# Tail of the fused gated block: splitting the last two experts' outputs into high and low parts, and the order of the final additions

A Trainium2 kernel in raw Bass, reviewed for correctness before it was run.

## The reference

~~~python
import numpy as np
import jax
import jax.numpy as jnp
def _softmax(x, axis=-1):
    return jax.nn.softmax(x, axis=axis)
def _gelu(x):
    return jax.nn.gelu(x, approximate=True)
def _silu(x):
    return jax.nn.silu(x)
def _sigmoid(x):
    return jax.nn.sigmoid(x)
def _layernorm(x, axis=-1, eps=1e-05):
    m = jnp.mean(x, axis=axis, keepdims=True)
    v = jnp.var(x, axis=axis, keepdims=True)
    return (x - m) / jnp.sqrt(v + eps)
def _scatter_add(tgt, idx, src, axis=0):
    return tgt.at[idx].add(src)
def _segment_sum(src, seg, n):
    return jax.ops.segment_sum(src, seg, n)
kernel_name = 'mk_flamingo_gated_d1_seqx_r8_34ac9a'
def setup_inputs(seed: int=0):
    np.random.seed(seed)
    _w = jnp.asarray
    def _rec_inputs():
        import jax
        import jax.numpy as jnp
        _rk = jax.random.key(seed)
        x = 0.0003765 + 1 * jax.random.normal(jax.random.fold_in(_rk, 1), (16, 128, 256), jnp.float32)
        _lenS = 128 - jax.random.randint(jax.random.fold_in(_rk, 7), (16,), 0, max(1, 128 // 4) + 1, jnp.int32)
        _lenS2 = 128 - jax.random.randint(jax.random.fold_in(_rk, 8), (16,), 0, max(1, 128 // 4) + 1, jnp.int32)
        _ctx_2048P = jax.random.normal(jax.random.fold_in(_rk, 11), (16, 16, 256), jnp.float32)
        _ctx_2048c = jax.random.dirichlet(jax.random.fold_in(_rk, 511), 0.3 * jnp.ones((16,), jnp.float32), (16, 128))
        _ctx_2048t = jnp.einsum('bsk,bkd->bsd', _ctx_2048c, _ctx_2048P)
        _ctx_2048t = _ctx_2048t * jax.lax.rsqrt(jnp.mean(jnp.square(_ctx_2048t)) + 1e-12) * 0.953939
        ctx_2048 = -0.000292821 + 1.00034 * (_ctx_2048t + 0.3 * jax.random.normal(jax.random.fold_in(_rk, 611), (16, 128, 256), jnp.float32))
        _g = jax.random.normal(jax.random.fold_in(_rk, 9001), (2, 1), jnp.float32)
        _g = jnp.sign(_g) * jnp.maximum(jnp.abs(_g), 1.0) + (_g == 0) * 1.0
        g_xattn = _g[0]
        g_ffn = _g[1]
        return (x, ctx_2048, g_xattn, g_ffn)
    x, ctx_2048, g_xattn, g_ffn = _rec_inputs()
    def _L0_xattn_setup():
        import jax, jax.numpy as jnp
        import numpy as np
        key = jax.random.key(seed)
        k1, k2, k3, k4, k5 = jax.random.split(key, 5)
        B, D_MODEL, L = (2, 128, 256)
        HEAD_DIM = 8
        H = D_MODEL // HEAD_DIM
        return {'k': jax.random.normal(k1, (B, D_MODEL, L), dtype=jnp.float32), 'v': jax.random.normal(k2, (B, D_MODEL, L), dtype=jnp.float32), 'q': jax.random.normal(k3, (B, D_MODEL, L), dtype=jnp.float32), 'ssm_kernel': jax.random.normal(k4, (H, L), dtype=jnp.float32), 'D': jax.random.normal(k5, (H,), dtype=jnp.float32), 'head_dim': HEAD_DIM}
    _L0_xattn_all = _L0_xattn_setup()
    _L0_xattn_in = {k: v for k, v in _L0_xattn_all.items() if k in ('ssm_kernel', 'D')}
    del _L0_xattn_all
    def _L0_ffn_setup():
        import jax, jax.numpy as jnp
        import numpy as np
        B, S, H = (2, 256, 256)
        E, K, F = (32, 4, 176)
        FS = 704
        EPS = 1e-06
        CAP = 128
        key = jax.random.key(seed)
        ks = jax.random.split(key, 10)
        s = 0.02
        return {'hidden_states': jax.random.normal(ks[0], (B, S, H), jnp.float32), 'w_norm': 1.0 + 0.02 * jax.random.normal(ks[1], (H,), jnp.float32), 'w_router': s * jax.random.normal(ks[2], (H, E), jnp.float32), 'w_gate': s * jax.random.normal(ks[3], (E, H, F), jnp.float32), 'w_up': s * jax.random.normal(ks[4], (E, H, F), jnp.float32), 'w_down': s * jax.random.normal(ks[5], (E, F, H), jnp.float32), 'sw_gate': s * jax.random.normal(ks[6], (H, FS), jnp.float32), 'sw_up': s * jax.random.normal(ks[7], (H, FS), jnp.float32), 'sw_down': s * jax.random.normal(ks[8], (FS, H), jnp.float32), 'w_shared_gate': s * jax.random.normal(ks[9], (H, 1), jnp.float32)}
    _L0_ffn_all = _L0_ffn_setup()
    _L0_ffn_in = {k: v for k, v in _L0_ffn_all.items() if k in ('w_norm', 'w_router', 'w_gate', 'w_up', 'w_down', 'sw_gate', 'sw_up', 'sw_down', 'w_shared_gate')}
    del _L0_ffn_all
    return {'x': x, 'ctx_2048': ctx_2048, 'g_xattn': g_xattn, 'g_ffn': g_ffn, 'L0_xattn_ssm_kernel': _L0_xattn_in['ssm_kernel'], 'L0_xattn_D': _L0_xattn_in['D'], 'L0_ffn_w_norm': _L0_ffn_in['w_norm'], 'L0_ffn_w_router': _L0_ffn_in['w_router'], 'L0_ffn_w_gate': _L0_ffn_in['w_gate'], 'L0_ffn_w_up': _L0_ffn_in['w_up'], 'L0_ffn_w_down': _L0_ffn_in['w_down'], 'L0_ffn_sw_gate': _L0_ffn_in['sw_gate'], 'L0_ffn_sw_up': _L0_ffn_in['sw_up'], 'L0_ffn_sw_down': _L0_ffn_in['sw_down'], 'L0_ffn_w_shared_gate': _L0_ffn_in['w_shared_gate']}
def reference(x, ctx_2048, g_xattn, g_ffn, L0_xattn_ssm_kernel, L0_xattn_D, L0_ffn_w_norm, L0_ffn_w_router, L0_ffn_w_gate, L0_ffn_w_up, L0_ffn_w_down, L0_ffn_sw_gate, L0_ffn_sw_up, L0_ffn_sw_down, L0_ffn_w_shared_gate):
    import jax
    import jax.numpy as jnp
    def _L0_xattn_ref(k, v, q, ssm_kernel, D, head_dim):
        import jax, jax.numpy as jnp
        import numpy as np
        B, HD, L = k.shape
        H = HD // head_dim
        fft_size = 2 * L
        k_ = k.reshape(B, H, head_dim, L)
        v_ = v.reshape(B, H, head_dim, L)
        q_ = q.reshape(B, H, head_dim, L)
        kv = jnp.einsum('bhil,bhjl->bijhl', k_, v_)
        kv_f = jnp.fft.rfft(kv, n=fft_size)
        kernel_f = jnp.fft.rfft(ssm_kernel, n=fft_size)
        y = jnp.fft.irfft(kv_f * kernel_f, n=fft_size)[..., :L]
        out = y + kv * D[None, None, None, :, None]
        out = jnp.einsum('bijhl,bhil->bjhl', out, q_)
        out = jnp.transpose(out, (0, 2, 1, 3)).reshape(B, H * head_dim, L)
        return out.astype(k.dtype)
    def _L0_ffn_ref(hidden_states, w_norm, w_router, w_gate, w_up, w_down, sw_gate, sw_up, sw_down, w_shared_gate):
        import jax, jax.numpy as jnp
        import numpy as np
        B, S, H = (2, 256, 256)
        E, K, F = (32, 4, 176)
        FS = 704
        EPS = 1e-06
        CAP = 128
        inp = hidden_states
        xf = inp.astype(jnp.float32)
        var = jnp.mean(xf * xf, axis=-1, keepdims=True)
        x = (w_norm * (xf * jax.lax.rsqrt(var + EPS))).astype(inp.dtype)
        Bq, Sq, Hq = x.shape
        x = x.reshape(-1, Hq)
        T = Bq * Sq
        logits = x @ w_router
        probs = jax.nn.softmax(logits.astype(jnp.float32), axis=-1)
        w_topk, sel = jax.lax.top_k(probs, K)
        w_topk = w_topk.astype(x.dtype)
        flat_e = sel.reshape(-1)
        order = jnp.argsort(flat_e)
        sorted_e = flat_e[order]
        counts = jnp.zeros((E,), jnp.int32).at[flat_e].add(1)
        starts = jnp.cumsum(counts) - counts
        pos = jnp.arange(T * K) - starts[sorted_e]
        tok = order // K
        valid = pos < CAP
        dest = jnp.where(valid, pos, CAP)
        buf = jnp.zeros((E, CAP + 1, Hq), x.dtype).at[sorted_e, dest].set(x[tok])
        buf = buf[:, :CAP]
        g = jnp.einsum('ech,ehf->ecf', buf, w_gate)
        u = jnp.einsum('ech,ehf->ecf', buf, w_up)
        y = jnp.einsum('ecf,efh->ech', jax.nn.silu(g) * u, w_down)
        wv = w_topk.reshape(-1)[order] * valid.astype(x.dtype)
        gath = y[sorted_e, jnp.minimum(pos, CAP - 1)]
        out = jnp.zeros((T, Hq), x.dtype).at[tok].add(gath * wv[:, None])
        sh = jax.nn.silu(x @ sw_gate) * (x @ sw_up) @ sw_down
        sh = jax.nn.sigmoid(x @ w_shared_gate) * sh
        out = out + sh
        return inp + out.reshape(Bq, Sq, Hq)
    x = x + jnp.tanh(g_xattn[0]) * _L0_xattn_ref(ctx_2048, ctx_2048, _layernorm(x, axis=-1), L0_xattn_ssm_kernel, L0_xattn_D, 8)
    x = x + jnp.tanh(g_ffn[0]) * _L0_ffn_ref(_layernorm(x, axis=-1), L0_ffn_w_norm, L0_ffn_w_router, L0_ffn_w_gate, L0_ffn_w_up, L0_ffn_w_down, L0_ffn_sw_gate, L0_ffn_sw_up, L0_ffn_sw_down, L0_ffn_w_shared_gate)
    return x
_drawn_inputs = setup_inputs
def setup_inputs(seed=0):
    import zlib
    import numpy as np
    out = dict(_drawn_inputs(seed))
    spreads = {}
    factors = {'L0_ffn_w_norm': 8.0,
     'L0_ffn_w_router': 8.0,
     'L0_ffn_w_gate': 8.0,
     'L0_ffn_w_up': 8.0,
     'L0_ffn_w_down': 8.0,
     'L0_ffn_sw_gate': 8.0,
     'L0_ffn_sw_up': 8.0,
     'L0_ffn_sw_down': 8.0,
     'L0_ffn_w_shared_gate': 8.0}
    for name, (base, spread) in spreads.items():
        noise = np.random.default_rng([zlib.crc32(name.encode()), seed]).standard_normal(out[name].shape)
        drawn = base * np.exp(spread * noise) if base else spread * noise
        out[name] = jnp.asarray(drawn.astype(out[name].dtype))
    for name, factor in factors.items():
        out[name] = (out[name] * factor).astype(out[name].dtype)
    return out
~~~

## The kernel before

This version passed the check below.

Parts that the change does not touch are left out, as marked.

~~~python
from contextlib import ExitStack
import concourse.bass as bass
from concourse import mybir
F32 = mybir.dt.float32
F32R = mybir.dt.float32r
BF16 = mybir.dt.bfloat16
U32 = mybir.dt.uint32
ALU = mybir.AluOpType
ACT = mybir.ActivationFunctionType
AX = mybir.AxisListType
P = 128
B, S, L = 16, 128, 256
HD = 8
H = S // HD
G, GB = 4, 4
NP_ = H // 2
E, K, F = 32, 4, 176
FC = F // 2
CAP = 128
FS = 704
NF = FS // P
FR = FS - NF * P
NJ = NF + 1
UNITS = NJ + GB
ROW = L + E + 1
NR = E + 1
ACCR = B * S + CAP
KPAD = 384
KVR = 8
HPART = (2, 2, 4, 8)
NPRE, NW, NX, NO = 5, 16, 8, 8
CLOSE, SOLO, OWN = 23, 28, 2
ADDED = E - OWN
OHN = 512
ONEHOT_AT = 28
LOAD2_AT, LOAD1_AT = 23, 28
ADD2_AT, ADD1_AT = 25, 29
FAR = 1.0e6
LN_EPS, RMS_EPS = 1e-5, 1e-6
UNIT_AT = {(1, 6): 0, (1, 7): 1,
           (2, 0): 2, (2, 1): 3, (2, 2): 4, (2, 3): 5, (2, 4): 6, (2, 5): 7, (2, 6): 8, (2, 7): 9,
           (3, 0): 10, (3, 1): 11, (3, 2): 12, (3, 3): 13, (3, 4): 14, (3, 5): 15, (3, 6): 16, (3, 7): 17}
LATE = 18
TWICE = range(20, 34)
WARM = 6
UNITS_EXPERT = range(34, 40)
UNIT_STEP = {27: (34,), 29: (35, 36, 37), 30: (38, 39)}
def flamingo_block(nc, x, ctx_in, g_xattn, g_ffn, ssm_kernel, ssm_D, w_norm, w_router, w_gate, w_up,
                   w_down, sw_gate, sw_up, sw_down, w_shared_gate, out):
    scratch_k = nc.dram_tensor("taps", [H, KPAD], F32).ap()
    buf = nc.dram_tensor("dispatched", [E * CAP, ROW], F32).ap()
    accs = [nc.dram_tensor(f"expert_sum{i}", [ACCR, L], F32).ap() for i in range(3)]
    with ExitStack() as stack:
        def sb(name, shape, dt=F32):
            return stack.enter_context(nc.sbuf_tensor(name, shape, dt))
        def ps(name, shape):
            return stack.enter_context(nc.psum_tensor(name, shape, F32))
        def sem(name):
            return stack.enter_context(nc.semaphore(name))
# ... lines 60 to 68 left out
        WGU, WD = 2 * 2 * F, 2 * L
        WSLOT = WGU + WD
        c_sizes = [H * L, 2 * NP_ * 16 * HD, 2 * NP_ * 16 * HD, KVR * 16 * 48, 2 * 16 * HD * HD, 2 * 2 * GB * S, GB * L, GB * L]
        e_sizes = [(NW - NPRE) * WSLOT, NX * ROW, NO * L, 2 * F, 2 * F, 2 * 2 * CAP, 2 * 2 * CAP, OHN]
        n_arena = max(sum(c_sizes), sum(e_sizes))
        with nc.sbuf_tensor("arena", [P, n_arena], F32) as arena:
            pass
        arena_sum = sb("arena_sum", [P, B * L])
        onehot = sb("onehot", [P, OWN, B * S], F32R)
        y_split = [sb("y_" + n, [P, OWN, L], F32R) for n in ("low", "high")]
        sb("arena_rest", [P, n_arena - B * L - OWN * B * S - 2 * OWN * L])
        c = parts(arena, c_sizes)
        TT = c[0].rearrange("m (h l) -> m h l", h=H)
# ... lines 82 to 84 left out
        Z = c[4].rearrange("l (a e j i) -> l a e j i", a=2, e=16, j=HD)
# ... lines 86 to 95 left out
        wd = [w[0:FC, WGU:].rearrange("p (c f) -> p c f", c=2) for w in slots]
        xe = c[1].rearrange("p (e r) -> p e r", e=NX)
        ye = c[2].rearrange("p (e l) -> p e l", e=NO)
        sge = c[3].rearrange("p (e f) -> p e f", e=2)
        ae = c[4].rearrange("p (e f) -> p e f", e=2)
        aeT = c[5][0:FC].rearrange("p (e c n) -> p e c n", e=2, c=2)
        xeT = c[6].rearrange("p (e c n) -> p e c n", e=2, c=2)
        iota_t = c[7]
        sums = [w[:, 0:B * L].rearrange("p (b l) -> p b l", l=L) for w in (pre, arena_sum, pre)]
        s_sizes = [2 * 2 * FS, 2 * 2 * FS, NJ * GB * S, 2 * GB * S, 2 * 2 * GB * S, 2 * 2 * GB * S]
        with nc.sbuf_tensor("shared", [P, sum(s_sizes)], F32) as shared:
            pass
        LO, HI = 0, 1
# ... lines 109 to 159 left out
        M = sb("M", [P, GB, E], BF16)
# ... lines 161 to 165 left out
        dsu = sb("dsu", [P, 2, GB * K], U32)
        ide = sb("ide", [P, NO], U32)
        Y = ps("Y", [P, 4, 512])
        pg = ps("pg", [P, 512])
# ... lines 170 to 199 left out
        def at_out(e):
            return pm[0:FC, 0:2 * CAP]
        def y_out(e):
            return (pd[:], Y[:, 3])[e % 2][:, 0:L]
        names = """ker_in k_zero taps_ready taps_out gate_in wr_in wn_in wr_ready sw_in swd_in w_high w_low
# ... lines 205 to 208 left out
            gate_done up_done silu_done act_ready down_done down_used dve pool
            e_tr e_xT e_gu e_silu e_act e_atr e_aT e_y e_yout sum2_used iota_ready onehot_done y_high y_low own_done fin_add""".split()
        s = {n: sem(n) for n in names}
        x_sem = [sem(f"x_in{g}") for g in range(G)]
# ... lines 213 to 216 left out
        wd_sem = [sem(f"down_weights_in{i}") for i in range(NW)]
        xe_sem = [sem(f"xe_in{i}") for i in range(NX)]
        add_sem = [sem(f"added{i}") for i in range(3)]
        FINE = (2, 1, 1)
        fin_sem = [[sem(f"sum{a}_in{i}") for i in range(FINE[a] * G)] for a in range(3)]
        def sum_of(e):
            if e < CLOSE:
# ... lines 224 to 227 left out
        def all_added(a):
            return 16 * sum(sum_of(e) == a for e in range(ADDED))
        def load_x(eng, g):
            eng.dma_start(x_sb[:, GB * g:GB * g + GB, :],
# ... lines 232 to 236 left out
        def _(sp):
# ... lines 238 to 289 left out
            def load_xe(e):
                sp.dma_start(xe[:, e % NX, :], buf[e * CAP:(e + 1) * CAP, :]).then_inc(xe_sem[e % NX], 16)
            for t in range(G):
                sp.wait_ge(disp_sem[t], 16 * GB * K)
            for e in range(NX):
                load_xe(e)
            def load_sum(a, i):
                if i == 0:
                    sp.wait_ge(add_sem[a], all_added(a))
                if a == 2:
                    sp.wait_ge(s["e_y"], LOAD2_AT + i)
                elif a == 1 and i == 0:
                    sp.wait_ge(s["e_y"], LOAD1_AT)
                elif i == 0:
                    sp.wait_ge(s["sum2_used"], 1)
                n = FINE[a] * G
                rows_ = B * S // n
                sp.dma_start(sums[a][:, i * B // n:(i + 1) * B // n], accs[a][i * rows_:(i + 1) * rows_, :].rearrange("(b p) l -> p b l", p=P)
                             ).then_inc(fin_sem[a][i], 16)
            PACE = [7 * j // 4 for j in range(E - NW)]
            for e in range(E):
                for j in range(E - NW):
                    if PACE[j] == e:
                        sp.wait_ge(s["e_y"], e + 1)
                        weights(j + NW)
                if e + NX < E:
                    sp.wait_ge(s["e_yout"], e + 1)
                    load_xe(e + NX)
                if LOAD2_AT <= e < LOAD2_AT + G:
                    load_sum(2, e - LOAD2_AT)
# ... lines 320 to 326 left out
        def _(pool):
# ... lines 328 to 370 left out
            def xn_low(t, c):
                pool.wait_ge(s["xnT_high"], 2 * t + c + 1)
                pool.tensor_tensor(xnT[LO][:, t % 2, c], xnT_f[:, c], f32(xnT[HI][:, t % 2, c]), ALU.subtract
                                   ).then_inc(s["xnT_low"], 1)
            query_pow(0)
# ... lines 376 to 393 left out
            for c in range(2):
                pool.wait_ge(s["w_high"], c + 1)
                for h in range(4):
                    cols = slice(h * FS // 2, (h + 1) * FS // 2)
                    ins = pool.tensor_tensor(swgu[LO][:, c, cols], swgu_raw[:, c, cols], f32(swgu[HI][:, c, cols]), ALU.subtract)
                ins.then_inc(s["w_low"], 1)
            for g in range(1, G):
# ... lines 401 to 430 left out
            pool.wait_ge(s["acc_init"], 48)
            for e in range(ADDED):
                a = sum_of(e)
                pool.wait_ge(s["e_yout"], e + 1)
                if adds_before(e):
                    pool.wait_ge(add_sem[a], adds_before(e))
                pool.indirect_dma_start(accs[a], bass.IndirectOffsetOnAxis(ap=ide[:, e % NO:e % NO + 1], axis=0),
                                        ye[:, e % NO, :], None, compute_op=ALU.add, bounds_check=last_row
                                        ).then_inc(add_sem[a], 16)
        @block.scalar
        def _(act_e):
# ... lines 442 to 444 left out
            def k_evac(g, b):
# ... lines 446 to 448 left out
                act_e.activation(kT[:, g % 2].rearrange("m p (c b h) i -> m c p b (h i)", c=2, b=GB)[:, :, :, b],
                                 k_bank(g, b)[:, 0:2 * P].rearrange("m (c p r) -> m c p r", c=2, p=NP_), ACT.Copy
                                 ).then_inc(s["k_evac"], 1)
            def q_evac(g, b):
# ... lines 453 to 455 left out
                act_e.activation(qT[:, g % 2].rearrange("m p (h c b) i -> m c (p h) b i", c=2, b=GB)[:, :, :, b],
                                 q_bank(g, b)[:, 0:2 * P].rearrange("m (c h i) -> m c h i", c=2, i=HD), ACT.Copy
                                 ).then_inc(s["q_evac"], 1)
            def query(g, b):
                act_e.wait_ge(s["nbq_ready"], g)
                act_e.wait_ge(s["q_tr"], GB * (g - 1) + b + 1)
                act_e.activation(q_st[:, b].rearrange("p (c l) -> p c l", c=2)[:, :, ::-1],
                                 x_sb[:, GB * g + b].rearrange("p (c l) -> p c l", c=2), ACT.Identity,
                                 bias=nbq[:, g % 2, b:b + 1], scale=rqs[:, g % 2, b:b + 1]).then_inc(s["q_ready"], 1)
            n_own = [0]
            def own(ins):
# ... lines 467 to 469 left out
            def q_stats(g):
# ... lines 471 to 473 left out
                for b in range(GB):
                    ins = act_e.activation(q_st[:, b], x_sb[:, GB * g + b], ACT.Copy, accum_out=qsum[:, b:b + 1])
                own(ins)
                own(act_e.activation(nmq[:], qsum[:], ACT.Copy, scale=-1.0 / L))
            def q_squares(g):
                for b in range(GB):
                    ins = act_e.activation(q_st[:, b], x_sb[:, GB * g + b], ACT.Square, bias=nmq[:, b:b + 1], accum_out=qss[:, b:b + 1])
                own(ins)
                act_e.activation(vq[:], qss[:], ACT.Copy, scale=1.0 / L, bias=LN_EPS).then_inc(s["stats_ready"], 1)
            def q_coef(g):
                act_e.wait_ge(s["rq_ready"], g + 1)
                act_e.activation(rqs[:, g % 2], rq[:], ACT.Copy)
                for b in range(GB):
                    ins = act_e.activation(nbq[:, g % 2, b:b + 1], nmq[:, b:b + 1], ACT.Copy, scale=rq[:, b:b + 1])
                ins.then_inc(s["nbq_ready"], 1)
            def token_coef(t):
                act_e.wait_ge(s["powed"], t + 1)
                act_e.activation(ba[:], rs[:, 0], ACT.Copy, scale=tg[:, 1:2])
                own(act_e.activation(nm[:], mv[:, :, 0], ACT.Copy, scale=-1.0))
                for b in range(GB):
                    act_e.activation(bb[:, b:b + 1], nm[:, b:b + 1], ACT.Copy, scale=ba[:, b:b + 1])
                act_e.activation(ba1[:], ba[:], ACT.Copy, bias=1.0).then_inc(s["coef_ready"], 1)
            def silu(n):
                gs, j = n // UNITS, n % UNITS
# ... lines 498 to 508 left out
            def token_rows(t):
# ... lines 510 to 514 left out
                for b in range(GB):
                    act_e.activation(rows[:, t % 2, b, 0:L], x_sb[:, GB * t + b], ACT.Identity,
                                           bias=nb1[:, b:b + 1], scale=rs[:, 1, b:b + 1])
                act_e.activation(rows[:, t % 2, :, L + E], tok[:, GB * t:GB * t + GB], ACT.Copy).then_inc(s["xn_ready"], 1)
            def xn_evac(t, c):
                act_e.wait_ge(s["xn_tr"], 2 * t + c + 1)
                if t:
                    act_e.wait_ge(s["lg_done"], t)
                    act_e.wait_ge(s["xnT_low"], 2 * t)
                act_e.activation(xnT_f[:, c], late_bank(t, c)[:], ACT.Copy, scale=wn[:, c:c + 1]).then_inc(s["xnT_f"], 1)
            def xn_high(t, c):
                act_e.wait_ge(s["xnT_f"], 2 * t + c + 1)
                if t >= 2:
                    act_e.wait_ge(s["gate_done"], NJ * (t - 1))
                act_e.activation(xnT[HI][:, t % 2, c], xnT_f[:, c], ACT.Copy).then_inc(s["xnT_high"], 1)
            def lg_copy(t):
                act_e.wait_ge(s["lg_done"], t + 1)
                if t:
                    act_e.wait_ge(s["topk_ready"], t)
                    act_e.wait_ge(s["ix_done"], t)
                act_e.activation(lg[:], pm[:, 0:GB * NR].rearrange("p (b n) -> p b n", b=GB), ACT.Copy).then_inc(s["lg_ready"], 1)
            def exps(t):
                act_e.wait_ge(s["topk_ready"], t + 1)
                act_e.activation(nmx[:], mx[:, :, 0], ACT.Copy, scale=-1.0).then_inc(s["nmx_ready"], 1)
                act_e.wait_ge(s["nmx_ready"], t + 1)
                for b in range(GB):
                    act_e.activation(ex[:, b, :], lg[:, b, 0:E], ACT.Exp, bias=nmx[:, b:b + 1], accum_out=esum[:, b:b + 1])
                own(act_e.activation(ez[:], lg[:, :, E], ACT.Exp, scale=-1.0))
                act_e.activation(ez[:], ez[:], ACT.Copy, bias=1.0).then_inc(s["exp_done"], 1)
            def base_rows(t):
                act_e.wait_ge(s["coef_ready"], t + 1)
                act_e.wait_ge(s["xn_ready"], t + 1)
                for b in range(GB):
                    xb = x_sb[:, GB * t + b]
                    ins = act_e.activation(xb, xb, ACT.Identity, bias=bb[:, b:b + 1], scale=ba1[:, b:b + 1])
                ins.then_inc(s["base_ready"], 1)
            for b in range(GB):
# ... lines 552 to 561 left out
            act_e.wait_ge(s["wr_in"], 32)
            act_e.activation(wr[:, :, E], wsg[:], ACT.Copy).then_inc(s["wr_ready"], 1)
            act_e.wait_ge(s["wn_in"], 16)
            q_stats(2)
            q_squares(2)
            act_e.wait_ge(s["sw_in"], 64)
            for c in range(2):
                act_e.activation(swgu[HI][:, c], swgu_raw[:, c], ACT.Copy).then_inc(s["w_high"], 1)
            q_coef(2)
            query(2, 0)
# ... lines 572 to 587 left out
                        for c in range(2):
                            xn_high(t, c)
                    if p == 6 and g + 2 < G:
                        q_stats(g + 2)
                    if p == 7 and g + 2 < G:
                        q_squares(g + 2)
                        q_coef(g + 2)
                        query(g + 2, 0)
                    if p == 4:
                        lg_copy(t)
                        if (g, p) in UNIT_AT:
                            silu(UNIT_AT[g, p])
                        if g > 1:
                            exps(t)
                    if p == 5:
                        token_coef(t)
                        base_rows(t)
                        if g == 1:
                            exps(t)
            t = G - 1
            token_rows(t)
            silu(LATE + 2)
            silu(LATE + 3)
            xn_evac(t, 0)
            xn_evac(t, 1)
            for c in range(2):
                xn_high(t, c)
            lg_copy(t)
            silu(LATE + 4)
            exps(t)
            silu(LATE + 5)
            token_coef(t)
            silu(LATE + 6)
            silu(LATE + 7)
            base_rows(t)
            for n in range(LATE + 8, UNITS_EXPERT[0]):
                silu(n)
            def e_xT(e):
                act_e.wait_ge(s["e_tr"], e + 1)
                if e >= 2:
                    act_e.wait_ge(s["e_gu"], e - 1)
                for c in range(2):
                    ins = act_e.activation(xeT[:, e % 2, c, :], xt_out(e)[:, c * P:(c + 1) * P], ACT.Copy, scale=wn[:, c:c + 1])
                ins.then_inc(s["e_xT"], 1)
            def e_silu(e):
                act_e.wait_ge(s["e_gu"], e + 1)
                if e >= 2:
                    act_e.wait_ge(s["e_act"], e - 1)
                act_e.activation(sge[:, e % 2, :], gu_out(e)[:, 0:F], ACT.Silu).then_inc(s["e_silu"], 1)
            def y_high(e):
                act_e.wait_ge(s["e_yout"], e + 1)
                act_e.activation(y_split[HI][:, e - ADDED], ye[:, e % NO, :], ACT.Copy).then_inc(s["y_high"], 1)
            e_xT(0)
            e_xT(1)
            for e in range(E):
                e_silu(e)
                if e + 2 < E:
                    e_xT(e + 2)
                for m in UNIT_STEP.get(e - 1, ()):
                    silu(m)
                if e >= ADDED + 2:
                    y_high(e - 2)
            y_high(E - 2)
            y_high(E - 1)
            for i in range(2 * G):
                act_e.wait_ge(s["fin_add"], i + 1)
                act_e.dma_start(out[2 * i:2 * i + 2].rearrange("b s l -> s b l"), x_sb[:, 2 * i:2 * i + 2, :]).then_inc(s["out_done"], 16)
        @block.vector
        def _(dve):
            n = [0]
            def mark(ins):
                n[0] += 1
                ins.then_inc(s["dve"], 1)
                return n[0]
            def after(k):
                dve.wait_ge(s["dve"], k)
            def link(ins):
                after(mark(ins))
            def x_tile(g, b):
                return x_sb[:, GB * g + b]
            dve.wait_ge(s["ker_in"], 32)
            link(dve.tensor_copy(kp[:, 0:L], k_raw[:, ::-1]))
            dve.wait_ge(s["k_zero"], 1)
            dve.tensor_tensor(kp[:, L - 1:L], kp[:, L - 1:L], d_sb[:], ALU.add).then_inc(s["taps_ready"], 1)
            def q_stats(g):
                dve.wait_ge(x_sem[g], 16)
                for b in range(GB):
                    ins = dve.bn_stats(st6[:, b, :], x_tile(g, b))
                link(ins)
                for b in range(GB):
                    ins = dve.bn_aggr(mvq[:, b, :], st6[:, b, :])
                link(ins)
                if g:
                    dve.wait_ge(s["rq_ready"], g)
                dve.tensor_scalar(vq[:], mvq[:, :, 1], LN_EPS, None, ALU.add).then_inc(s["stats_ready"], 1)
            def q_coef(g):
                dve.wait_ge(s["rq_ready"], g + 1)
                dve.tensor_copy(rqs[:, g % 2], rq[:])
                dve.scalar_tensor_tensor(out=nbq[:, g % 2], in0=mvq[:, :, 0], scalar=-1.0, in1=rq[:], op0=ALU.mult, op1=ALU.mult
                                         ).then_inc(s["nbq_ready"], 1)
            q_stats(0)
            dve.wait_ge(s["rq_ready"], 1)
# ... lines 690 to 711 left out
            def reduce(g, p):
# ... lines 713 to 716 left out
                dve.tensor_reduce(oT[:, g % 2, :, 2 * HD * p:2 * HD * (p + 1)].rearrange("l e (a j) -> l a e j", a=2),
                                  Z[:, p % 2].rearrange("l (a e) j t -> l a e j t", a=2), AX.X, ALU.add).then_inc(s["o_ready"], 1)
            def use(n):
                gs, j = n // UNITS, n % UNITS
# ... lines 721 to 729 left out
                else:
# ... lines 731 to 733 left out
                    dve.scalar_tensor_tensor(out=x_tile(gs, b), in0=down_out(n), scalar=sgf[:, gs, b:b + 1], in1=x_tile(gs, b),
                                             op0=ALU.mult, op1=ALU.add).then_inc(s["down_used"], 1)
            x1_mark, sgf_mark = {}, {}
            def x1(t, half):
# ... lines 738 to 741 left out
                for i in range(2):
                    xt = x_tile(t, 2 * half + i).rearrange("p (c l) -> p c l", c=2)
                    ins = dve.scalar_tensor_tensor(out=xt, in0=o[:, i, :, ::-1], scalar=tg[:, 0:1], in1=xt,
                                                   op0=ALU.mult, op1=ALU.add)
                ins.then_inc(s["x1_half"], 1)
            def token_stats(t):
                dve.wait_ge(s["x1_half"], 2 * t + 2)
                for b in range(GB):
                    ins = dve.bn_stats(sx6[:, b, :], x_tile(t, b))
                x1_mark[t] = mark(ins)
            def token_vars(t):
                after(x1_mark[t])
# ... lines 754 to 758 left out
                if t:
                    dve.wait_ge(s["powed"], t)
                dve.tensor_scalar(vs[:, 1], mv[:, :, 1], 1.0 + RMS_EPS, RMS_EPS * LN_EPS, ALU.mult, ALU.add)
                dve.tensor_scalar(vs[:, 0], mv[:, :, 1], LN_EPS, None, ALU.add).then_inc(s["x1_ready"], 1)
            def token_shift(t):
                dve.wait_ge(s["powed"], t + 1)
# ... lines 765 to 785 left out
            def top_masks(t):
                if t:
                    dve.wait_ge(s["rank_done"], t)
                with nc.allow_low_precision(reason="sums of zeros and at most one 1"):
                    dve.tensor_reduce(M[:], oh[:].rearrange("p b k e -> p b e k"), AX.X, ALU.add).then_inc(s["m_ready"], 1)
            def token_gates(t):
                dve.wait_ge(s["exp_done"], t + 1)
                if t >= 2:
                    dve.wait_ge(disp_sem[t - 2], 16 * GB * K)
                k = mark(dve.reciprocal(esum[:], esum[:]))
                j = mark(dve.reciprocal(ez[:], ez[:]))
                after(k)
                dve.scalar_tensor_tensor(out=rows[:, t % 2, :, L:L + E], in0=ex[:], scalar=tg[:, 1:2],
                                         in1=esum[:].rearrange("p (b e) -> p b e", e=1).broadcast_to([P, GB, E]),
                                         op0=ALU.mult, op1=ALU.mult).then_inc(s["rows_ready"], 1)
                after(j)
                sgf_mark[t] = mark(dve.tensor_scalar(sgf[:, t], ez[:], tg[:, 1:2], None, ALU.mult))
            def token_ranks(t):
                dve.wait_ge(s["rank_done"], t + 1)
                first = carry[:].rearrange("p (b e) -> p b e", b=1).broadcast_to([P, GB, E])
                link(dve.tensor_tensor(rk[:], pm[:, 0:GB * E].rearrange("p (b e) -> p b e", b=GB), first, ALU.add))
                link(dve.tensor_tensor(ge[:], rk[:], limit[:].rearrange("p (b e) -> p b e", b=1).broadcast_to([P, GB, E]), ALU.is_ge))
                dve.tensor_tensor(carry[:], carry[:], pm[:, GB * E:(GB + 1) * E], ALU.add).then_inc(s["rank_used"], 1)
            def token_slots(t):
                link(dve.scalar_tensor_tensor(out=rk[:], in0=ge[:], scalar=FAR, in1=rk[:], op0=ALU.mult, op1=ALU.add))
                link(dve.tensor_tensor(pk[:], oh[:], rk[:].rearrange("p b (k e) -> p b k e", k=1).broadcast_to([P, GB, K, E]), ALU.mult))
                link(dve.tensor_reduce(dst[:], pk[:], AX.X, ALU.add))
                if t >= 2:
                    dve.wait_ge(disp_sem[t - 2], 16 * GB * K)
# ... lines 815 to 876 left out
            def e_aT(e):
                dve.wait_ge(s["e_atr"], e + 1)
                if e >= 2:
                    dve.wait_ge(s["e_y"], e - 1)
                dve.tensor_copy(aeT[:, e % 2], at_out(e).rearrange("f (c n) -> f c n", c=2)).then_inc(s["e_aT"], 1)
            def e_yout(e):
                if e >= NO:
                    dve.wait_ge(add_sem[sum_of(e - NO)], adds_before(e - NO) + 16)
                dve.wait_ge(s["e_y"], e + 1)
                if e < ADDED:
                    dve.tensor_copy(ide[:, e % NO:e % NO + 1], xe[:, e % NX, ROW - 1:ROW])
                dve.tensor_scalar(ye[:, e % NO, :], y_out(e), xe[:, e % NX, L + e:L + e + 1], None, ALU.mult
                                  ).then_inc(s["e_yout"], 1)
            def onehot_part(i, k):
                if i == 0 and k == 0:
                    dve.wait_ge(s["iota_ready"], 1)
                if k == 0:
                    dve.wait_ge(s["e_y"], ONEHOT_AT)
                    dve.wait_ge(xe_sem[(ADDED + i) % NX], 16 * ((ADDED + i) // NX) + 16)
                ins = dve.tensor_scalar(onehot[:, i, k * OHN:(k + 1) * OHN], iota_t, xe[:, (ADDED + i) % NX, ROW - 1:ROW], -1.0 * k * OHN,
                                        ALU.subtract, ALU.is_equal)
                if k == 3:
                    ins.then_inc(s["onehot_done"], 1)
            def y_low(e):
                dve.wait_ge(s["y_high"], e - ADDED + 1)
                dve.tensor_tensor(y_split[LO][:, e - ADDED], ye[:, e % NO, :], f32(y_split[HI][:, e - ADDED]), ALU.subtract
                                  ).then_inc(s["y_low"], 1)
            def x_pair(i):
                return x_sb[:, 2 * i:2 * i + 2, :]
            downs = [0]
            def add_sum(a, i):
                dve.wait_ge(fin_sem[a][i], 16)
                dve.wait_ge(s["base_ready"], G)
                dve.wait_ge(s["down_used"], downs[0])
                group = x_sb[:, GB * i:GB * i + GB, :]
                link(dve.tensor_tensor(group, group, sums[a][:, GB * i:GB * i + GB], ALU.add))
            for m in range(UNITS_EXPERT[0]):
                downs[0] += m % UNITS >= NJ
            e_act(0)
            e_act(1)
            e_aT(0)
            for e in range(E):
                if e + 2 < E:
                    e_act(e + 2)
                if e + 1 < E:
                    e_aT(e + 1)
                if e > ADDED:
                    y_low(e - 1)
                e_yout(e)
                if e == ADD1_AT + 1:
                    add_sum(1, G - 2)
                    add_sum(1, G - 1)
                for m in UNIT_STEP.get(e, ()):
                    use(m)
                    downs[0] += m % UNITS >= NJ
                    if m == 36:
                        add_sum(1, 0)
                        add_sum(1, 1)
                if ADD2_AT <= e < ADD2_AT + G:
                    add_sum(2, e - ADD2_AT)
                    if e == ADD2_AT + G - 1:
                        dve.sem_inc(s["sum2_used"], 1)
                for k in range(4 * OWN):
                    if ONEHOT_AT + k // 4 == e:
                        onehot_part(k // 4, k % 4)
            y_low(E - 1)
            dve.wait_ge(s["down_used"], GB * G)
            two = {}
            def add_own(i):
                dve.wait_ge(s["own_done"], i + 1)
                after(two[i])
                dve.tensor_tensor(x_pair(i), x_pair(i), own_out(i).rearrange("p (b l) -> p b l", b=2), ALU.add).then_inc(s["fin_add"], 1)
            for i in range(2 * G):
                dve.wait_ge(fin_sem[0][i], 16)
                two[i] = mark(dve.tensor_tensor(x_pair(i), x_pair(i), sums[0][:, 2 * i:2 * i + 2], ALU.add))
                if i:
                    add_own(i - 1)
            add_own(2 * G - 1)
        @block.tensor
        def _(pe):
            def k_tr(g, b):
                pe.wait_ge(ctx_sem[b], 16 * (g + 1))
                if g:
                    pe.wait_ge(s["q_evac"], GB * g + b)
                for c in range(2):
                    ins = pe.transpose(k_bank(g, b)[:, c * P:(c + 1) * P], ctx_st[:, b, c * P:(c + 1) * P], ident[:])
                ins.then_inc(s["k_tr"], 1)
            def q_tr(g, b):
                pe.wait_ge(s["q_ready"], GB * g + b + 1)
                for c in range(2):
                    ins = pe.transpose(q_bank(g, b)[:, c * P:(c + 1) * P], q_st[:, b, c * P:(c + 1) * P], ident[:])
                ins.then_inc(s["q_tr"], 1)
            def conv(g, p):
                k = NP_ * g + p
                pe.wait_ge(s["kv_ready"], k + 1)
                if k >= 2:
                    pe.wait_ge(s["y_used"], k - 1)
                else:
                    pe.wait_ge(s["q_evac"], 2 * k + 2)
                for hh in range(2):
                    h = 2 * p + hh
                    for i in range(len(HPART)):
                        if g == 0 and h == sum(HPART[:i]):
                            pe.wait_ge(hankel_sem[i], 16)
                    yv = Y[:, 2 * (p % 2) + hh, :].rearrange("l (c b n) -> l c b n", c=2, b=GB)[:, :, :, 0:48]
                    kvv = kv[:, p % KVR].rearrange("m (c b h) n -> m c b h n", c=2, b=GB)[:, :, :, hh]
                    pe.matmul(yv[:, 0], TT[:, h, P:L], kvv[:, 0], start=True, stop=True)
                    pe.matmul(yv[:, 1], TT[:, h, 0:P], kvv[:, 0], start=True, stop=False)
                    ins = pe.matmul(yv[:, 1], TT[:, h, P:L], kvv[:, 1], start=False, stop=True)
                ins.then_inc(s["conv_done"], 1)
            PARTS = ((HI, HI), (HI, LO), (LO, HI))
            def split_product(out_, gs, col):
                n = len(PARTS) * 2
                for k in range(n):
                    c = k // len(PARTS)
                    a, b = PARTS[k % len(PARTS)]
                    ins = pe.matmul(out_, swgu[a][:, c, col:col + P], xnT[b][:, gs % 2, c, :], start=(k == 0), stop=(k == n - 1))
                return ins
            def gate(gs, j):
                n, k = UNITS * gs + j, NJ * gs + j
                if j == 0:
                    pe.wait_ge(s["w_low"], 2)
                    pe.wait_ge(s["xnT_low"], 2 * gs + 2)
                    if gs and n not in TWICE:
                        pe.wait_ge(s["down_used"], GB * gs)
                if n == TWICE[0]:
                    pe.wait_ge(s["y_used"], NP_ * G)
# ... lines 1004 to 1135 left out
            def x_tr(e):
                pe.wait_ge(xe_sem[e % NX], 16 * (e // NX) + 16)
                if e == 0:
                    pe.wait_ge(s["act_ready"], NJ * (G - 1) + 1)
                if e:
                    pe.wait_ge(s["e_xT"], e)
                for c in range(2):
                    ins = pe.transpose(xt_out(e)[:, c * P:(c + 1) * P], xe[:, e % NX, c:L:2], ident[:])
                ins.then_inc(s["e_tr"], 1)
            def gate_up_e(e):
                pe.wait_ge(gu_sem[e % NW], 32 * (e // NW) + 32)
                pe.wait_ge(s["e_xT"], e + 1)
                if e == 0:
                    pe.wait_ge(s["act_ready"], NJ * (G - 1) + 3)
                if e >= 2:
                    pe.wait_ge(s["e_act"], e - 1)
                for c in range(2):
                    ins = pe.matmul(gu_out(e), xeT[:, e % 2, c, :], wgu[e % NW][:, :, c, :], start=(c == 0), stop=(c == 1))
                ins.then_inc(s["e_gu"], 1)
            def a_tr(e):
                pe.wait_ge(s["e_act"], e + 1)
                if e == 0:
                    pe.wait_ge(s["down_used"], GB * (G - 1))
                    pe.wait_ge(s["act_ready"], NJ * (G - 1) + TWICE[-1] % UNITS + 1)
                else:
                    pe.wait_ge(s["e_aT"], e)
                for c in range(2):
                    ins = pe.transpose(at_out(e)[:, c * CAP:(c + 1) * CAP], ae[:, e % 2, c:F:2], ident[:])
                ins.then_inc(s["e_atr"], 1)
            def down_e(e):
                pe.wait_ge(wd_sem[e % NW], 16 * (e // NW) + 16)
                pe.wait_ge(s["e_aT"], e + 1)
                if e >= 2:
                    pe.wait_ge(s["e_yout"], e - 1)
                for c in range(2):
                    ins = pe.matmul(y_out(e), aeT[:, e % 2, c, :], wd[e % NW][:, c, :], start=(c == 0), stop=(c == 1))
                ins.then_inc(s["e_y"], 1)
            x_tr(0)
            x_tr(1)
            gate_up_e(0)
            x_tr(2)
            gate_up_e(1)
            a_tr(0)
            for e in range(E):
                if e + 3 < E:
                    x_tr(e + 3)
                if e + 2 < E:
                    gate_up_e(e + 2)
                if e + 1 < E:
                    a_tr(e + 1)
                down_e(e)
                for m in UNIT_STEP.get(e, ()):
                    unit(m)
            def own(i, b, e):
                for part in (HI, LO):
                    ins = pe.matmul(own_out(i)[:, b * L:(b + 1) * L], onehot[:, e, (2 * i + b) * S:(2 * i + b + 1) * S],
                                    y_split[part][:, e], start=(e == 0 and part == HI), stop=(e == OWN - 1 and part == LO))
                return ins
            pe.wait_ge(s["down_used"], GB * G)
            pe.wait_ge(s["e_xT"], E)
            pe.wait_ge(s["onehot_done"], OWN)
            pe.wait_ge(s["y_low"], OWN - 1)
            EARLY = 6
            for i in range(EARLY):
                for e in range(OWN - 1):
                    own(i, 0, e)
            pe.wait_ge(s["y_low"], OWN)
            for i in range(2 * G):
                for b in range(2):
                    for e in range(OWN):
                        if i >= EARLY or b or e == OWN - 1:
                            ins = own(i, b, e)
                ins.then_inc(s["own_done"], 1)
_INS = ['x', 'ctx_2048', 'g_xattn', 'g_ffn', 'L0_xattn_ssm_kernel', 'L0_xattn_D', 'L0_ffn_w_norm', 'L0_ffn_w_router',
        'L0_ffn_w_gate', 'L0_ffn_w_up', 'L0_ffn_w_down', 'L0_ffn_sw_gate', 'L0_ffn_sw_up', 'L0_ffn_sw_down',
        'L0_ffn_w_shared_gate']
def kernel(**inputs):
    import numpy as _np
    import concourse.bacc as _bacc
    from concourse import mybir as _mybir
    from concourse.bass_utils import run_bass_kernel_spmd as _run
    nc = _bacc.Bacc("TRN2", target_bir_lowering=False, num_devices=1)
    arrays, args = {}, []
    for name in _INS:
        a = _np.ascontiguousarray(inputs[name])
        arrays[f"in_{name}_dram"] = a
        args.append(nc.dram_tensor(f"in_{name}_dram", a.shape, _mybir.dt.from_np(a.dtype), kind="ExternalInput").ap())
    args.append(nc.dram_tensor("out_0_dram", (B, S, L), F32, kind="ExternalOutput").ap())
    flamingo_block(nc, *args)
    r = _run(nc, [arrays], core_ids=[0])
    return r.results[0]["out_0_dram"]
~~~

## The change

The last two experts are not scattered through DRAM. Their outputs are split into float32r high and low parts and added to the tokens by one-hot matmuls. The change shortens this tail by letting the scalar engine form the high part straight from the down-projection's PSUM result, with the routing gate as its scale, in parallel with the vector engine's own gated copy. The vector engine uses the freed time to add the first pair of scattered sums before it computes the last low part, and the tensor engine starts seven instead of six output pairs early.

~~~diff
--- before.py
+++ after.py
@@ -634,10 +634,10 @@
                 if e >= 2:
                     act_e.wait_ge(s["e_act"], e - 1)
                 act_e.activation(sge[:, e % 2, :], gu_out(e)[:, 0:F], ACT.Silu).then_inc(s["e_silu"], 1)
             def y_high(e):
-                act_e.wait_ge(s["e_yout"], e + 1)
-                act_e.activation(y_split[HI][:, e - ADDED], ye[:, e % NO, :], ACT.Copy).then_inc(s["y_high"], 1)
+                act_e.wait_ge(s["e_y"], e + 1)
+                act_e.activation(y_split[HI][:, e - ADDED], y_out(e), ACT.Copy, scale=xe[:, e % NX, L + e:L + e + 1]).then_inc(s["y_high"], 1)
             e_xT(0)
             e_xT(1)
             for e in range(E):
                 e_silu(e)
@@ -938,19 +938,21 @@
                         dve.sem_inc(s["sum2_used"], 1)
                 for k in range(4 * OWN):
                     if ONEHOT_AT + k // 4 == e:
                         onehot_part(k // 4, k % 4)
-            y_low(E - 1)
             dve.wait_ge(s["down_used"], GB * G)
             two = {}
+            dve.wait_ge(fin_sem[0][0], 16)
+            two[0] = mark(dve.tensor_tensor(x_pair(0), x_pair(0), sums[0][:, 0:2], ALU.add))
+            y_low(E - 1)
             def add_own(i):
                 dve.wait_ge(s["own_done"], i + 1)
                 after(two[i])
                 dve.tensor_tensor(x_pair(i), x_pair(i), own_out(i).rearrange("p (b l) -> p b l", b=2), ALU.add).then_inc(s["fin_add"], 1)
             for i in range(2 * G):
-                dve.wait_ge(fin_sem[0][i], 16)
-                two[i] = mark(dve.tensor_tensor(x_pair(i), x_pair(i), sums[0][:, 2 * i:2 * i + 2], ALU.add))
                 if i:
+                    dve.wait_ge(fin_sem[0][i], 16)
+                    two[i] = mark(dve.tensor_tensor(x_pair(i), x_pair(i), sums[0][:, 2 * i:2 * i + 2], ALU.add))
                     add_own(i - 1)
             add_own(2 * G - 1)
         @block.tensor
         def _(pe):
@@ -1194,9 +1196,9 @@
             pe.wait_ge(s["down_used"], GB * G)
             pe.wait_ge(s["e_xT"], E)
             pe.wait_ge(s["onehot_done"], OWN)
             pe.wait_ge(s["y_low"], OWN - 1)
-            EARLY = 6
+            EARLY = 7
             for i in range(EARLY):
                 for e in range(OWN - 1):
                     own(i, 0, e)
             pe.wait_ge(s["y_low"], OWN)
~~~

## The check

The check is the build for the chip, then a run in the instruction-level simulator with its race detector on. The run must end, and the outputs must be finite and agree with the reference within bounds. The ways it can end:

A. it passes
B. a data race: two accesses to the same memory (SBUF, PSUM or DRAM) that nothing orders, a PSUM bank conflict among them
C. a semaphore race: a wait that different increments can meet, or an increment or clear that is not ordered with a wait and can change what the wait sees
D. deadlock or hang: instructions wait on each other for ever, whether the build finds the cycle, the simulator stops, or the run times out
E. NaN or inf turns up in an output or on the way
F. wrong values: finite, but they differ from the reference by more than the check allows
G. a read of memory that was never written or still holds another tile's data, or an access out of bounds
H. the build refuses the kernel: no space, an operand or instruction that the hardware rules do not allow, or a check of the builder such as low-precision accumulation
I. the chip stops the program with an error

## The review, before the run

Riskiest first: the edge that was removed.

**`ye`, from `e_yout` to `y_low`.** `e_yout(e)` writes `ye[:, e % NO, :]` on the vector engine, and `y_low(e)` reads it there. Before, the order ran through the scalar engine: `y_high` waited for `e_yout >= e + 1`, and `y_low` waits for `y_high`. Now `y_high` waits for `s["e_y"]`, which the tensor engine raises, so `y_high` no longer says anything about `ye`.

- e = 30: after `e_yout(30)`, the same trip runs `add_sum(1, G - 2)` and `add_sum(1, G - 1)`, since `ADD1_AT + 1` is 30. Each ends in `link`, a wait on a later vector instruction. `y_low(30)` is therefore still covered, by accident.
- e = 31: after `e_yout(31)` there is no `add_sum`, no unit and no `onehot_part`. Next come `wait_ge(s["down_used"], 16)`, whose last increment is from trip 30, and `fin_sem[0][0]`. That load depends on adds of experts below 30 and on `sum2_used`. Then `two[0] = mark(...)` runs without `after`, and `y_low(31)` waits only for `y_high >= 2`. No wait seen here covers `e_yout(31)`; an SP wait in the omitted lines is unlikely to.

Program order on one engine does not make a read after a write safe; the Trainium skill's VectorE page says so. The kernel follows that rule everywhere else: `link`, `after(two[i])` with another instruction in between, and the vector engine waiting on its own `down_used`. One intervening add may hide stale data on silicon, but it is not a semaphore edge for a race detector.

**PSUM banks of `y_out(30)` and `y_out(31)`.** `e_yout(e)` on the vector engine and `y_high(e)` on the scalar engine now both start at `e_y >= e + 1`. Both read the same 256 columns of `pd` or `Y[:, 3]` on all partitions, and nothing orders them. The Trainium skill's PSUM page counts a ScalarE read beside a VectorE read of one bank and quadrant as a collision. Whether this detector flags two reads is less certain, but the accesses are unordered.

**`EARLY = 7`.** The early matmuls run after `y_low >= 1`, when `y_out(31)` may still be in use. That is safe only if `own_out(6)` is not `Y[:, 3]`; its definition is not shown. `pd` is free by then: `y_low(30)` follows `y_high(30)` and the vector engine's read of `pd`. For i = 6 the accumulation is sound: b = 0 starts early and closes before b = 1 starts in that bank.

**Checked and found safe.**
- Gate operand: `xe[:, e % NX, L + e]` reaches column 287 of 289. `x_tr(e)` waited for its DMA, and the scalar engine inherits that through `e_y`. Slots 30 and 31 are not reloaded.
- `y_split` over the weight arena: offsets 8192 to 9216 fall in the slots of experts 27 and 28, if slots are laid out in order. `e_y >= 31` is later than both.
- `own` reads of `y_split`: `y_low >= 2` implies both `y_high`.
- Counts: `y_high` 2, `y_low` 2, `fin_add` 8, `own_done` 8. The `two` indices each get one mark, and index 0 is not done twice.
- Deadlock: `two[0]` needs `down_used`, scattered sums and `sum2_used`, none of which needs `y_low(31)`. `add_own(0)` comes after `y_low(31)`.
- Numerics: the high part is now rounded from a separate product, and the low part takes up the difference. A scale operand with `ACT.Copy` is already used in `e_xT`.
- Build: PSUM in, SBUF float32r out, one per-partition scale; nothing new in shape.

Least trust: `y_low(E - 1)` reading `ye` after `e_yout(E - 1)` with no wait between, together with the shared `y_out` bank.

Chances: A 16%, B 77%, C 1%, D 1%, E 1%, F 2%, G 1%, H 1%, I 0%.
Forecast: B.

## The result

The version failed with a data race.

~~~text
PsumBankConflict: PSUM bank conflict (core 0): Activation READ(pd) and the earlier DVE READ(pd) both use PSUM bank 6, partitions 0-31, and nothing orders them: the earlier instruction is DVE instruction #479 and engine Activation is only synchronized with DVE instructions through #469. Two engines may not access one 2048-byte PSUM bank within the same 32-partition quadrant at the same time, reads included and whether or not their bytes overlap (here partitions 0-127 on DVE and 0-127 on Activation): the bank is one single-ported RAM per partition and the hardware does not arbitrate. On trn2 the NEFF runs to completion and NRT reports TRAINIUM_NC_ERROR_TYPE_PSUM_COLLISION (NRT_EXEC_COMPLETED_WITH_ERR, code 1004), a colliding read can return corrupted data and a colliding Activation or DVE write is mostly dropped; measured for every pairing of a PE write, an Activation read or write and a DVE read or write in one block, clean across quadrants and across banks. Order the two with a semaphore wait, or put them on different banks. (neuron-cc's scheduler fences such pairs, in a pass concourse does not run; Tile serializes the accesses to each PSUM bank.)
Prior Instruction I-2373 : DVE TensorScalarPtr wait:S[e_y]>=31 out=[dt.float32@arena_set+17224:[[20480, 128], [1, 256]]] in=[dt.float32@pd_set:[[512, 128], [1, 256]], dt.float32@arena_set+15396:[[20480, 128], [1, 1]]] op0=AluOpType.mult reverse0=False op1=AluOpType.bypass reverse1=False apply_transpose=False is_tensor_scalar_addr=False is_scalar_tensor_tensor=False is_tensor_tensor_scan=False negate_second_output=False  update:S[e_yout]++1
Current Instruction I-1367 : ACT Activation wait:S[e_y]>=31 out=[dt.float32r@y_high_set:[[512, 128], [1, 256]]] in=[dt.float32@pd_set:[[512, 128], [1, 256]], 0, dt.float32@arena_set+15396:[[20480, 128], [1, 1]], 0] func=ActivationFunctionType.Copy  update:S[y_high]++1
~~~

## The repair

A later version passed the same check. Against the failing version:

~~~diff
--- before.py
+++ after.py
@@ -629,20 +629,20 @@
                 for c in range(2):
                     ins = act_e.activation(xeT[:, e % 2, c, :], xt_out(e)[:, c * P:(c + 1) * P], ACT.Copy, scale=wn[:, c:c + 1])
                 ins.then_inc(s["e_xT"], 1)
             def e_silu(e):
                 act_e.wait_ge(s["e_gu"], e + 1)
                 if e >= 2:
                     act_e.wait_ge(s["e_act"], e - 1)
                 act_e.activation(sge[:, e % 2, :], gu_out(e)[:, 0:F], ACT.Silu).then_inc(s["e_silu"], 1)
             def y_high(e):
-                act_e.wait_ge(s["e_y"], e + 1)
-                act_e.activation(y_split[HI][:, e - ADDED], y_out(e), ACT.Copy, scale=xe[:, e % NX, L + e:L + e + 1]).then_inc(s["y_high"], 1)
+                act_e.wait_ge(s["e_yout"], e + 1)
+                act_e.activation(y_split[HI][:, e - ADDED], ye[:, e % NO, :], ACT.Copy).then_inc(s["y_high"], 1)
             e_xT(0)
             e_xT(1)
             for e in range(E):
                 e_silu(e)
                 if e + 2 < E:
                     e_xT(e + 2)
                 for m in UNIT_STEP.get(e - 1, ()):
                     silu(m)
                 if e >= ADDED + 2:
@@ -924,27 +924,29 @@
                     y_low(e - 1)
                 e_yout(e)
                 if e == ADD1_AT + 1:
                     add_sum(1, G - 2)
                     add_sum(1, G - 1)
                 for m in UNIT_STEP.get(e, ()):
                     use(m)
                     downs[0] += m % UNITS >= NJ
                     if m == 36:
+                        for k in range(4):
+                            onehot_part(1, k)
                         add_sum(1, 0)
                         add_sum(1, 1)
                 if ADD2_AT <= e < ADD2_AT + G:
                     add_sum(2, e - ADD2_AT)
                     if e == ADD2_AT + G - 1:
                         dve.sem_inc(s["sum2_used"], 1)
-                for k in range(4 * OWN):
-                    if ONEHOT_AT + k // 4 == e:
-                        onehot_part(k // 4, k % 4)
+                if e == ONEHOT_AT:
+                    for k in range(4):
+                        onehot_part(0, k)
             dve.wait_ge(s["down_used"], GB * G)
             two = {}
             dve.wait_ge(fin_sem[0][0], 16)
             two[0] = mark(dve.tensor_tensor(x_pair(0), x_pair(0), sums[0][:, 0:2], ALU.add))
             y_low(E - 1)
             def add_own(i):
                 dve.wait_ge(s["own_done"], i + 1)
                 after(two[i])
                 dve.tensor_tensor(x_pair(i), x_pair(i), own_out(i).rearrange("p (b l) -> p b l", b=2), ALU.add).then_inc(s["fin_add"], 1)
@@ -1191,19 +1193,19 @@
             def own(i, b, e):
                 for part in (HI, LO):
                     ins = pe.matmul(own_out(i)[:, b * L:(b + 1) * L], onehot[:, e, (2 * i + b) * S:(2 * i + b + 1) * S],
                                     y_split[part][:, e], start=(e == 0 and part == HI), stop=(e == OWN - 1 and part == LO))
                 return ins
             pe.wait_ge(s["down_used"], GB * G)
             pe.wait_ge(s["e_xT"], E)
             pe.wait_ge(s["onehot_done"], OWN)
             pe.wait_ge(s["y_low"], OWN - 1)
-            EARLY = 7
+            EARLY = 6
             for i in range(EARLY):
                 for e in range(OWN - 1):
                     own(i, 0, e)
             pe.wait_ge(s["y_low"], OWN)
             for i in range(2 * G):
                 for b in range(2):
                     for e in range(OWN):
                         if i >= EARLY or b or e == OWN - 1:
                             ins = own(i, b, e)
~~~

## Which parts matter

Each of these was run through the same check:

- only the part of the repair at lines 638 to 639 (from `act_e.wait_ge(s["e_y"], e + 1)`) of the failing version: passed the check
- only the part of the repair at lines 933 to 933 (from `add_sum(1, 0)`) of the failing version: failed with a data race ("PsumBankConflict: PSUM bank conflict (core 0): DVE READ(pd) and the earlier Activation READ(pd) both use PSUM bank 6, partitions 0-31, and nothing orders them: the earlier instruction is Activation instruction #316 and engine DVE is only synchronized with Activation instructions through #315. Two engines may not access one 2048-byte PSUM bank within the same 32-partition quadrant at the same time, reads included and whether or not their bytes overlap (here partitions 0-127 on Activation and 0-127 on DVE): the bank is one single-ported RAM per partition a")
- only the part of the repair at lines 939 to 941 (from `for k in range(4 * OWN):`) of the failing version: failed with a data race, as before
- only the part of the repair at lines 1200 to 1200 (from `EARLY = 7`) of the failing version: failed with a data race, as before

## Why

**The fault.** Two engines read one PSUM bank with no order between them. `y_out(e)` is `(pd[:], Y[:, 3])[e % 2][:, 0:L]`, so `y_out(30)` is `pd`. On the vector engine, `e_yout(e)` waits `dve.wait_ge(s["e_y"], e + 1)` and reads `y_out(e)`. The change made the scalar engine do the same in `y_high(e)`: it waits `act_e.wait_ge(s["e_y"], e + 1)` and reads `y_out(e)`.

Both waits are met by the same tensor-engine increment in `down_e(e)`. That orders each reader after the matmul, but not one reader against the other. Before the change, `y_high` read `ye` in SBUF and waited on `e_yout`, so only the vector engine read the bank in this step.

**How the message comes about.** Both printed instructions carry `wait:S[e_y]>=31`, and e + 1 = 31 gives e = 30. The DVE instruction has `pd_set` as input, the gate column as scalar and `update:S[e_yout]++1`: it is `e_yout(30)`. The Activation instruction writes `y_high_set` and has `update:S[y_high]++1`: it is `y_high(30)`. In the scalar engine's code `if e >= ADDED + 2:` needs e of at least 32, which the loop never reaches, so this is the call `y_high(E - 2)` after the loop.

The tool found the scalar engine synchronized with DVE only through #469, while the read in question is #479. By reading, expert 31 has the same unordered pair on `Y[:, 3]`; the run stopped before any report of it.

**The repair.** Lines 638 to 639 remove the fault, and alone they pass the check. `y_high` waits for `e_yout` again and reads `ye`, so the scalar engine no longer touches `pd` or `Y[:, 3]` here. This is a cure: the second PSUM reader is gone, and the remaining reader is the vector engine.

The same two lines restore a second edge. `y_low(31)` reads `ye` and waits only on `y_high`. With `y_high` waiting on `e_yout`, that wait again covers the write of `ye`. No run separates this from the bank conflict.

**What has nothing to do with it.**
- `EARLY = 6` alone still fails, and the version that passes with lines 638 to 639 alone keeps `EARLY = 7`.
- The move of `onehot_part` is split over two parts of the repair. Each alone still fails with a data race, and the version that passes with lines 638 to 639 alone has neither. The two together without the other lines were not run.
- The new place of `two[0]` before `y_low(E - 1)` stays in the final version.

The run with only line 933 reports the pair the other way round: `DVE READ(pd)` after `the earlier Activation READ(pd)`. Either engine can come first, as two waits on one increment allow.

**Not settled.** Whether the detector would have reported the `ye` read in `y_low(31)`, had the bank conflict not stopped the run first. A version that keeps the PSUM read but waits on `e_yout` would order the two reads and restore the `ye` edge, but give up their overlap; not run.

## On a chip

Harm is to be expected if the two reads overlap in time, which one increment releasing both makes possible. The Trainium skill's PSUM page says that a ScalarE read beside a VectorE read of one bank and quadrant was measured to raise `PSUM_COLLISION`, with the run ending in status 1004 and colliding readers mostly getting wrong data. No run of this kernel's failing version on a chip is recorded here.

## The review in hindsight

The forecast B was right. The review also named the reported pair: "`e_yout(e)` on the vector engine and `y_high(e)` on the scalar engine now both start at `e_y >= e + 1`", on "the same 256 columns of `pd` or `Y[:, 3]`".

The flaw is the ranking. It put the `ye` edge to `y_low(31)` first and wrote of the bank "Whether this detector flags two reads is less certain". The PSUM page it leaned on counts reads against reads as a collision. The bank pair also arises at e = 30, ahead of `y_low(31)`. No run confirms the first-ranked suspicion as a fault the tool reports, though the lines that cure the bank conflict close it too.

Its doubt about `EARLY = 7`, which it left open because `own_out` is not shown, is closed for the repaired `y_high`: that version passed with `EARLY = 7` in place.

## What to carry to other kernels

When a change gives a PSUM result a second reader on another engine, look for a wait between the two readers, not only between each reader and the matmul. Two waits for the same count of the producer's semaphore can release both readers at once, and a ScalarE read beside a VectorE read of one bank and quadrant is a conflict even though nothing is written. When a wait is moved to an earlier semaphore, list everything the old wait ordered, later users included, and find a new edge for each.
